# A change to a kernel

A Trainium2 kernel in raw Bass. Each change is traced through the code before it is run; then its result is given, and at the end why.

## The inputs

From the reference program:

~~~python
kernel_name = 'mk_seq_postln_d2_jaxref_r8_ebc5c9'
~~~

The reference program's inputs, by name, type and shape:

~~~text
L0_attn_x: float32 [16, 256, 128]
L0_attn_W_in: float32 [256, 128]
L0_attn_b_in: float32 [256]
L0_attn_conv_w: float32 [256, 1, 4]
L0_attn_conv_b: float32 [256]
L0_attn_W_x: float32 [64, 256]
L0_attn_b_x: float32 [64]
L0_attn_W_dt: float32 [64, 256]
L0_attn_b_dt: float32 [64]
L0_attn_A_log: float32 [64]
L0_attn_D_mat: float32 [64, 256]
L0_attn_W_out: float32 [128, 256]
L0_attn_b_out: float32 [128]
L0_ffn_router_gate: float32 [8, 128]
L0_ffn_w_gate: float32 [8, 512, 128]
L0_ffn_router_up: float32 [8, 128]
L0_ffn_w_up: float32 [8, 512, 128]
L0_ffn_router_down: float32 [8, 512]
L0_ffn_w_down: float32 [8, 128, 512]
L1_attn_ln_gamma: float32 [128]
L1_attn_ln_beta: float32 [128]
L1_attn_W_in: float32 [512, 128]
L1_attn_conv_w: float32 [256, 1, 4]
L1_attn_conv_b: float32 [256]
L1_attn_W_out: float32 [128, 256]
L1_attn_A: float32 [16, 16]
L1_attn_Bm: float32 [16, 256]
L1_attn_Cm: float32 [16, 256]
L1_ffn_Wqkv: float32 [6, 128, 3072]
L1_ffn_q_scale: float32 [6, 64]
L1_ffn_k_scale: float32 [6, 64]
L1_ffn_Wo: float32 [6, 1024, 128]
L1_ffn_ln_g: float32 [6, 128]
L1_ffn_ln_b: float32 [6, 128]
L1_ffn_W1: float32 [6, 128, 682]
L1_ffn_b1: float32 [6, 682]
L1_ffn_W2: float32 [6, 341, 128]
L1_ffn_b2: float32 [6, 128]
~~~

## The kernel

This version passes the check below. Parts that the changes do not touch are left out, as marked.

~~~python
from contextlib import ExitStack
import numpy as np
import concourse.bass as bass
from concourse import mybir
F32 = mybir.dt.float32
BF16 = mybir.dt.bfloat16
I32 = mybir.dt.int32
U32 = mybir.dt.uint32
ALU = mybir.AluOpType
ACT = mybir.ActivationFunctionType
AX = mybir.AxisListType
NSEQ, L, D, P = 16, 256, 128, 128
T = L // P
DI = 256
CI = DI // P
TAPS = 4
S0, S1 = 64, 16
NE, FI = 8, 512
CF = FI // P
# ... lines 20 to 23 left out
HALF = D // 2
HC = 3
EPS = 1e-5
ROUNDS = 3
RS = 1 + 4 * ROUNDS
VRS = 3 + 3 * ROUNDS
MAGIC = float(0x5F3759DF)
class Steps:
    def __init__(self, ctx, nc, name, steps):
        self.sem = ctx.enter_context(nc.semaphore(name))
        self.index, k = {}, 0
        for s in steps.split():
            s, _, m = s.partition("*")
            k += int(m or 1)
            self.index[s] = k
        self.per = k
    def passed(self, n):
        return n * self.per
    def at(self, step, n, back=0):
        return n * self.per + (self.index[step] - back)
def later(n):
    return not isinstance(n, int) or n > 0
def each_sequence(eng, body):
    body(0)
    with eng.Fori(1, NSEQ) as s:
        body(s)
def at_rest(eng):
    eng.nop(nofuse=True)
def newton_rsqrt(eng, st, n, step, y, var, h, t):
    def own(k):
        count = st.at(step, n, RS - k)
        if not isinstance(count, int) or count > 0:
            eng.wait_ge(st.sem, count)
            at_rest(eng)
    own(0)
    eng.tensor_scalar(h, var, -0.5, 0.0, ALU.mult, ALU.add).then_inc(st.sem, 1)
    for r in range(ROUNDS):
        if r:
            own(1 + 4 * r)
        eng.tensor_tensor(t, y, y, ALU.mult).then_inc(st.sem, 1)
        own(2 + 4 * r)
        eng.tensor_tensor(t, t, h, ALU.mult).then_inc(st.sem, 1)
        own(3 + 4 * r)
        eng.tensor_scalar(t, t, 1.0, 1.5, ALU.mult, ALU.add).then_inc(st.sem, 1)
        own(4 + 4 * r)
        eng.tensor_tensor(y, y, t, ALU.mult).then_inc(st.sem, 1)
def vector_rsqrt(v, st, n, step, y, var, h, t):
    def own(k):
        v.wait_ge(st.sem, st.at(step, n, VRS - k))
    own(0)
    v.tensor_scalar(y.bitcast(I32), var.bitcast(I32), 1, None, ALU.logical_shift_right).then_inc(st.sem, 1)
    v.tensor_scalar(h, var, -0.5, None, ALU.mult).then_inc(st.sem, 1)
    own(1)
    v.tensor_scalar(y.bitcast(I32), y.bitcast(I32), -1.0, MAGIC, ALU.mult, ALU.add).then_inc(st.sem, 1)
    for r in range(ROUNDS):
        own(3 + 3 * r)
        v.tensor_tensor(t, y, y, ALU.mult).then_inc(st.sem, 1)
        own(4 + 3 * r)
        v.tensor_tensor(t, t, h, ALU.mult).then_inc(st.sem, 1)
        own(5 + 3 * r)
        v.scalar_tensor_tensor(y, t, 1.5, y, ALU.add, ALU.mult).then_inc(st.sem, 1)
def layernorm_stats(v, st, n, src, stats, mv, step_in):
    for t in range(T):
        v.bn_stats(stats[:, t, :], src(t)).then_inc(st.sem, 1)
    v.wait_ge(st.sem, st.at(step_in + "bn", n))
    at_rest(v)
    for t in range(T):
        v.bn_aggr(mv[:, t, :], stats[:, t, :]).then_inc(st.sem, 1)
def rsqrt_seed(v, st, n, pre, var, bits):
    v.tensor_scalar(bits, var, 1, None, ALU.logical_shift_right).then_inc(st.sem, 1)
    v.wait_ge(st.sem, st.at(pre + "sh", n))
    v.tensor_scalar(bits, bits, -1.0, MAGIC, ALU.mult, ALU.add).then_inc(st.sem, 1)
def program(nc, I, out):
    top = ExitStack()
    with top:
        X = top.enter_context(nc.sbuf_tensor("X", [P, NSEQ, T, D], F32))
        ident = top.enter_context(nc.sbuf_tensor("ident", [P, P], F32))
        ssm_phase(nc, I, X, ident)
        moe_phase(nc, I, X, ident)
        ssm2_phase(nc, I, X, ident)
        transformer_phase(nc, I, X, ident, out)
def tools(nc):
    ctx = ExitStack()
    def sb(name, shape, dt=F32):
        return ctx.enter_context(nc.sbuf_tensor(name, shape, dt))
    def ps(name, shape, dt=F32):
        return ctx.enter_context(nc.psum_tensor(name, shape, dt))
# ... lines 111 to 288 stand in the diff
        wg = sb("b_wg", [P, NE, FI])
        wu = sb("b_wu", [P, NE, FI])
        wd = sb("b_wd", [P, CF, NE * D])
        rgu = sb("b_rgu", [P, 2 * NE])
        rd = sb("b_rd", [P, CF, NE])
        iota = sb("b_iota", [P, NE])
        xst = [sb(f"b_xst{i}", [P, L]) for i in range(2)]
        xT = sb("b_xT", [P, L])
        lg = sb("b_lg", [P, 3 * T, NE])
        mx = sb("b_mx", [P, 3 * T, 8])
        ix = sb("b_ix", [P, 3 * T, 8], U32)
        ixf = sb("b_ixf", [P, 3 * T, 8])
        df = sb("b_df", [P, 3 * T])
        ex = sb("b_ex", [P, 3 * T])
        sm = sb("b_sm", [P, 3 * T])
        pr = sb("b_pr", [P, 2, 3 * T])
        oh = sb("b_oh", [P, 3 * T, NE])
        o2 = sb("b_o2", [P, 3 * T, NE])
        cb = sb("b_cb", [P, 3 * T, NE])
        xc = sb("b_xc", [P, T, 2 * NE, D])
        xcT = [sb(f"b_xcT{i}", [P, 2 * NE, L]) for i in range(2)]
        sig = sb("b_sig", [P, CF * L])
        it = sb("b_it", [P, CF, L])
        acc = sb("b_acc", [P, T, D])
        stats = sb("b_stats", [P, T, 6])
        mv = sb("b_mv", [P, T, 2])
        ve = sb("b_ve", [P, T])
        y = sb("b_y", [P, T])
        h = sb("b_h", [P, T])
        tt = sb("b_t", [P, T])
        pg = ps("b_pg", [P, CF * L])
        pu = ps("b_pu", [P, CF * L])
        pd = ps("b_pd", [P, NE * D])
        pm = [ps("b_pm0", [P, 512]), ps("b_pm1", [P, 512])]
        pdown = [pg, pd]
        loaded = ctx.enter_context(nc.semaphore("b_loaded"))
        route = "mx*{0} ix*{0} xf df sm p0 p1 oh*{0} o2*{0} cb"
        pr_ = Steps(ctx, nc, "b_pe_r", f"xt lg ct*{2 * NE}")
        vr = Steps(ctx, nc, "b_dve_r", "lc " + route.format(2 * T) + f" xc*{T * 2 * NE}")
        ar = Steps(ctx, nc, "b_act_r", f"xT ex ctc*{2 * NE}")
        gr = Steps(ctx, nc, "b_pool_r", "st")
        pm_ = Steps(ctx, nc, "b_pe_m", "g*2 u ld d0 d1")
        vm = Steps(ctx, nc, "b_dve_m", "gu lc " + route.format(T) + f" acc0*{NE} acc1*{NE} bn*2 ag*2 ve nw*{VRS} out*2")
        am_ = Steps(ctx, nc, "b_act_m", "sig*2 ex")
        LOADS = 6
        block = ctx.enter_context(nc.Block())
        def passes(run, eng):
            run((0, 0), None)
            run((1, 1), (0, 0))
            with eng.Fori(0, (NSEQ - 2) // 2) as i:
                for p in range(2):
                    n = 2 * i + (2 + p)
                    run((n, p), (n - 1, 1 - p))
            run(None, (NSEQ - 1, 1))
        @block.sync
        def _(e):
            for dst, src in [(rgu[:, :], I["b_rgu"]), (iota[:, :], I["iota"]), (rd[:, :, :], I["b_rd"]),
                             (wg[:, :, :], I["b_wg"]), (wu[:, :, :], I["b_wu"]), (wd[:, :, :], I["b_wd"])]:
                e.dma_start(dst, src).then_inc(loaded, 16)
        @block.gpsimd
        def _(e):
            def run(R, M):
                if R:
                    n, p = R
                    if not isinstance(n, int) or n >= 2:
                        e.wait_ge(vm.sem, vm.at("acc1", n - 2))
                        at_rest(e)
                    e.tensor_copy(xst[p][:, :], X[:, n, :, :].rearrange("p t d -> p (t d)")).then_inc(gr.sem, 1)
            passes(run, e)
        @block.vector
        def _(e):
            e.wait_ge(loaded, 16 * LOADS)
            def top2(st, act, n, a, b):
                e.wait_ge(st.sem, st.at("lc", n))
                at_rest(e)
# ... lines 364 to 366 left out
                at_rest(e)
# ... lines 368 to 371 left out
                e.tensor_tensor(df[:, a:b], mx[:, a:b, 1], mx[:, a:b, 0], ALU.subtract).then_inc(st.sem, 1)
                e.wait_ge(act.sem, act.at("ex", n))
                e.tensor_scalar(sm[:, a:b], ex[:, a:b], 1.0, None, ALU.add).then_inc(st.sem, 1)
                e.wait_ge(st.sem, st.at("sm", n))
                e.reciprocal(pr[:, 0, a:b], sm[:, a:b]).then_inc(st.sem, 1)
                e.wait_ge(st.sem, st.at("p0", n))
                e.tensor_tensor(pr[:, 1, a:b], pr[:, 0, a:b], ex[:, a:b], ALU.mult).then_inc(st.sem, 1)
                e.wait_ge(st.sem, st.at("p1", n))
                for j in range(a, b):
                    e.tensor_scalar(oh[:, j, :], iota[:, :], ixf[:, j, 0:1], pr[:, 0, j:j + 1], ALU.is_equal, ALU.mult)\
                        .then_inc(st.sem, 1)
                for j in range(a, b):
                    e.tensor_scalar(o2[:, j, :], iota[:, :], ixf[:, j, 1:2], pr[:, 1, j:j + 1], ALU.is_equal, ALU.mult)\
                        .then_inc(st.sem, 1)
                e.wait_ge(st.sem, st.at("o2", n))
                e.tensor_tensor(cb[:, a:b, :], oh[:, a:b, :], o2[:, a:b, :], ALU.add).then_inc(st.sem, 1)
                e.wait_ge(st.sem, st.at("cb", n))
            def run(R, M):
                if R:
                    n, p = R
                    e.wait_ge(pr_.sem, pr_.at("lg", n))
                    e.tensor_copy(lg[:, 0:2 * T, :], pm[1][:, 0:2 * T * NE].rearrange("p (j n) -> p j n", n=NE))\
                        .then_inc(vr.sem, 1)
                    top2(vr, ar, n, 0, 2 * T)
                    for x in range(2 * NE):
                        for t in range(T):
                            j = 2 * t + x // NE
                            e.tensor_scalar(xc[:, t, x, :], xst[p][:, t * D:(t + 1) * D], cb[:, j, x % NE:x % NE + 1],
                                            None, ALU.mult).then_inc(vr.sem, 1)
                if M:
# ... lines 402 to 404 left out
                    e.tensor_tensor(it[:, :, :].rearrange("p c l -> p (c l)"), pu[:, :], sig[:, :], ALU.mult).then_inc(vm.sem, 1)
# ... lines 406 to 409 left out
                    for t in range(T):
                        e.wait_ge(pm_.sem, pm_.at(f"d{t}", m))
                        for x in range(NE):
                            if x:
                                e.wait_ge(vm.sem, vm.at(f"acc{t}", m, NE - x))
                            e.scalar_tensor_tensor(acc[:, t, :], pdown[t][:, x * D:(x + 1) * D], cb[:, 2 * T + t, x:x + 1],
                                                   acc[:, t, :] if x else xst[p][:, t * D:(t + 1) * D],
                                                   ALU.mult, ALU.add).then_inc(vm.sem, 1)
                    e.wait_ge(vm.sem, vm.at("acc1", m))
                    layernorm_stats(e, vm, m, lambda t: acc[:, t, :], stats, mv, "")
                    e.wait_ge(vm.sem, vm.at("ag", m))
                    e.tensor_scalar(ve[:, :], mv[:, :, 1], EPS, None, ALU.add).then_inc(vm.sem, 1)
                    vector_rsqrt(e, vm, m, "nw", y[:, :], ve[:, :], h[:, :], tt[:, :])
                    e.wait_ge(vm.sem, vm.at("nw", m))
                    for t in range(T):
                        e.tensor_scalar(X[:, m, t, :], acc[:, t, :], mv[:, t, 0:1], y[:, t:t + 1], ALU.subtract, ALU.mult)\
# ... lines 426 to 428 left out
        def _(e):
            def run(R, M):
                if R:
                    n, p = R
                    e.wait_ge(pr_.sem, pr_.at("xt", n))
                    e.activation(xT[:, :], pm[0][:, 0:L], ACT.Copy).then_inc(ar.sem, 1)
                    e.wait_ge(vr.sem, vr.at("df", n))
                    e.activation(ex[:, 0:2 * T], df[:, 0:2 * T], ACT.Exp).then_inc(ar.sem, 1)
                if M:
                    m, q = M
                    for j in range(2):
                        e.wait_ge(pm_.sem, pm_.at("g", m, 1 - j))
                        if j == 0 and later(m):
                            e.wait_ge(vm.sem, vm.at("gu", m - 1))
                        e.activation(sig[:, j * 512:(j + 1) * 512], pg[:, j * 512:(j + 1) * 512], ACT.Silu).then_inc(am_.sem, 1)
                if R:
                    for x in range(2 * NE):
                        e.wait_ge(pr_.sem, pr_.at("ct", n, 2 * NE - 1 - x))
                        e.activation(xcT[p][:, x, :], pm[x % 2][:, 0:L], ACT.Copy).then_inc(ar.sem, 1)
                if M:
                    e.wait_ge(vm.sem, vm.at("df", m))
                    e.activation(ex[:, 2 * T:3 * T], df[:, 2 * T:3 * T], ACT.Exp).then_inc(am_.sem, 1)
            passes(run, e)
        @block.tensor
        def _(e):
            e.wait_ge(loaded, 16 * LOADS)
            def run(R, M):
                def r_xt():
                    if R:
                        n, p = R
                        e.wait_ge(gr.sem, gr.at("st", n))
                        if later(n):
                            e.wait_ge(ar.sem, ar.at("ctc", n - 1))
                        for t in range(T):
                            m = e.transpose(pm[0][:, t * P:(t + 1) * P], xst[p][:, t * P:(t + 1) * P], ident[:, :])
# ... lines 464 to 474 left out
                def r_ct(a, b):
                    if R:
                        n, p = R
                        for x in range(a, b):
                            e.wait_ge(vr.sem, vr.at("xc", n, T * (2 * NE - 1 - x)))
                            if x >= 2:
                                e.wait_ge(ar.sem, ar.at("ctc", n, 2 * NE + 1 - x))
                            for t in range(T):
                                m = e.transpose(pm[x % 2][:, t * P:(t + 1) * P], xc[:, t, x, :], ident[:, :])
                            m.then_inc(pr_.sem, 1)
                def m_experts(r, a, b):
                    if M:
                        m, p = M
                        w, o = ((wg, pg), (wu, pu))[r]
                        if a == 0:
                            if r == 0:
                                e.wait_ge(ar.sem, ar.at("ctc", m))
                                if later(m):
                                    e.wait_ge(vm.sem, vm.at("acc0", m - 1))
                            elif later(m):
# ... lines 495 to 512 left out
                def m_down(t):
                    if M:
                        m, p = M
                        if t and later(m):
# ... lines 517 to 538 left out
def ssm2_phase(nc, I, X, ident):
    ctx, sb, ps = tools(nc)
    NK = 8
    with ctx:
# ... lines 543 to 547 left out
        wot = sb("c_wot", [P, CI, D])
# ... lines 549 to 559 left out
        res = sb("c_res", [P, T, D])
        stats = sb("c_stats", [P, T, 6])
        mv = sb("c_mv", [P, 2, T, 2])
        ve = sb("c_ve", [P, 2, T])
        y = sb("c_y", [P, 2, T])
        h = sb("c_h", [P, T])
        tt = sb("c_t", [P, T])
        px = ps("c_px", [P, 512])
        pc = ps("c_pc", [P, CI, L])
        pz = ps("c_pz", [P, CI, L])
# ... lines 570 to 572 left out
        loaded = ctx.enter_context(nc.semaphore("c_loaded"))
        vset = ctx.enter_context(nc.semaphore("c_vset"))
        pset = ctx.enter_context(nc.semaphore("c_pset"))
        gset = ctx.enter_context(nc.semaphore("c_gset"))
        pe = Steps(ctx, nc, "c_pe", f"xt v conv z dbl*{NK} k y")
        va = Steps(ctx, nc, "c_va", f"Ibn*2 Iag*2 Ive Ish Isd xh*2 v0 hd*{NK} ad*{NK} kc ky res bn*2 ag*2 ve sh sd out*2"
                   .replace(f"hd*{NK} ad*{NK}", " ".join(f"hd{k} ad{k}" for k in range(NK))))
        aa = Steps(ctx, nc, "c_aa", "xn sg*2 sz")
        ga = Steps(ctx, nc, "c_ga", f"Irs*{RS} rs*{RS}")
        LOADS = 9
        block = ctx.enter_context(nc.Block())
        @block.sync
        def _(e):
            for dst, src in [(winT[:, :], I["c_winT"]), (winu[:, :, :], I["c_winu"]),
# ... lines 587 to 589 left out
                e.dma_start(dst, src).then_inc(loaded, 16)
        @block.gpsimd
        def _(e):
            e.memset(xn[:, 0:TAPS - 1], 0.0).then_inc(gset, 1)
            def sequence(s):
                e.wait_ge(va.sem, va.at("Isd", s))
                at_rest(e)
                newton_rsqrt(e, ga, s, "Irs", y[:, 0, :], ve[:, 0, :], h[:, :], tt[:, :])
                e.wait_ge(va.sem, va.at("sd", s))
                e.wait_ge(ga.sem, ga.at("Irs", s))
                at_rest(e)
                newton_rsqrt(e, ga, s, "rs", y[:, 1, :], ve[:, 1, :], h[:, :], tt[:, :])
            each_sequence(e, sequence)
        @block.vector
        def _(e):
            e.wait_ge(loaded, 16 * LOADS)
            for k in range(TAPS):
                e.tensor_tensor(wc[:, k, :], winT[:, 0:DI], cwb[:, k, :], ALU.mult).then_inc(vset, 1)
            e.wait_ge(pset, 1)
            e.tensor_copy(bw[:, :], po[:, 0:S1]).then_inc(vset, 1)
            for k in range(1, NK):
                e.wait_ge(pset, k + 1)
                e.tensor_copy(am[:, k, :, :], pst[0][:, 0:2 * S1].rearrange("p (a b) -> p a b", a=2)).then_inc(vset, 1)
            e.wait_ge(vset, TAPS + NK)
            def sequence(s):
                layernorm_stats(e, va, s, lambda t: X[:, s, t, :], stats, mv[:, 0, :, :], "I")
                e.wait_ge(va.sem, va.at("Iag", s))
                e.tensor_scalar(ve[:, 0, :], mv[:, 0, :, 1], EPS, None, ALU.add).then_inc(va.sem, 1)
                e.wait_ge(va.sem, va.at("Ive", s))
                rsqrt_seed(e, va, s, "I", ve[:, 0, :].bitcast(I32), y[:, 0, :].bitcast(I32))
                e.wait_ge(ga.sem, ga.at("Irs", s))
                for t in range(T):
                    e.tensor_scalar(xh[:, t, :], X[:, s, t, :], mv[:, 0, t, 0:1], y[:, 0, t:t + 1], ALU.subtract, ALU.mult)\
                        .then_inc(va.sem, 1)
                e.wait_ge(pe.sem, pe.at("v", s))
                e.tensor_copy(st[0][:, :], po[0:S1, 0:L]).then_inc(va.sem, 1)
                for k in range(NK):
                    a, b, d = st[k % 2], st[(k + 1) % 2], 1 << k
                    e.wait_ge(va.sem, va.at(f"ad{k - 1}" if k else "v0", s))
                    e.tensor_copy(b[:, 0:d], a[:, 0:d]).then_inc(va.sem, 1)
                    e.wait_ge(pe.sem, pe.at("dbl", s, NK - 1 - k))
                    e.tensor_tensor(b[:, d:L], pst[k % 2][:, 0:L - d], a[:, d:L], ALU.add).then_inc(va.sem, 1)
                e.wait_ge(aa.sem, aa.at("sg", s))
                e.wait_ge(pe.sem, pe.at("k", s))
                e.tensor_tensor(yT[:, :, :], pk[:, :, :], sg[:, :, :], ALU.add).then_inc(va.sem, 1)
                e.wait_ge(va.sem, va.at("kc", s))
                e.wait_ge(aa.sem, aa.at("sz", s))
                e.tensor_tensor(yT[:, :, :], yT[:, :, :], sz[:, :, :], ALU.mult).then_inc(va.sem, 1)
                e.wait_ge(pe.sem, pe.at("y", s))
                e.scalar_tensor_tensor(res[:, :, :], X[:, s, :, :], 2.0, po[:, 0:L].rearrange("p (t d) -> p t d", t=T),
                                       ALU.mult, ALU.add).then_inc(va.sem, 1)
                e.wait_ge(va.sem, va.at("res", s))
                layernorm_stats(e, va, s, lambda t: res[:, t, :], stats, mv[:, 1, :, :], "")
                e.wait_ge(va.sem, va.at("ag", s))
                e.tensor_scalar(ve[:, 1, :], mv[:, 1, :, 1], EPS, None, ALU.add).then_inc(va.sem, 1)
                e.wait_ge(va.sem, va.at("ve", s))
                rsqrt_seed(e, va, s, "", ve[:, 1, :].bitcast(I32), y[:, 1, :].bitcast(I32))
                e.wait_ge(ga.sem, ga.at("rs", s))
                for t in range(T):
                    e.tensor_scalar(X[:, s, t, :], res[:, t, :], mv[:, 1, t, 0:1], y[:, 1, t:t + 1], ALU.subtract, ALU.mult)\
                        .then_inc(va.sem, 1)
            each_sequence(e, sequence)
        @block.scalar
        def _(e):
            e.wait_ge(loaded, 16 * LOADS)
            e.wait_ge(gset, 1)
            def sequence(s):
                e.wait_ge(pe.sem, pe.at("xt", s))
                e.activation(xn[:, TAPS - 1:], px[:, 0:L], ACT.Identity, bias=gb[:, 1:2], scale=gb[:, 0:1]).then_inc(aa.sem, 1)
                e.wait_ge(pe.sem, pe.at("conv", s))
                for c in range(CI):
                    e.activation(sg[:, c, :], pc[:, c, :], ACT.Silu, bias=cvb[:, c:c + 1]).then_inc(aa.sem, 1)
                e.wait_ge(pe.sem, pe.at("z", s))
                e.activation(sz[:, :, :], pz[:, :, :], ACT.Sigmoid).then_inc(aa.sem, 1)
            each_sequence(e, sequence)
        @block.tensor
        def _(e):
            e.wait_ge(loaded, 16 * LOADS)
# ... lines 668 to 670 left out
            for k in range(1, NK):
                if k > 1:
                    e.wait_ge(vset, TAPS + k)
                e.matmul(pst[0][:, 0:S1], am[:, k - 1, 1, :], am[:, k - 1, 0, :], start=True, stop=True)
                e.matmul(pst[0][:, S1:2 * S1], am[:, k - 1, 0, :], am[:, k - 1, 1, :], start=True, stop=True).then_inc(pset, 1)
            e.wait_ge(vset, TAPS + NK)
            def sequence(s):
                e.wait_ge(va.sem, va.at("xh", s))
                for t in range(T):
                    m = e.transpose(px[:, t * P:(t + 1) * P], xh[:, t, :], ident[:, :])
                m.then_inc(pe.sem, 1)
                e.wait_ge(aa.sem, aa.at("xn", s))
                e.matmul(po[0:S1, 0:L], bw[:, :], xn[:, TAPS - 1:], start=True, stop=True).then_inc(pe.sem, 1)
                for c in range(CI):
                    for k in range(TAPS):
                        m = e.matmul(pc[:, c, :], wc[:, k, c * P:(c + 1) * P], xn[:, k:k + L], start=k == 0, stop=k == TAPS - 1)
                m.then_inc(pe.sem, 1)
                for c in range(CI):
                    m = e.matmul(pz[:, c, :], winT[:, DI + c * P:DI + (c + 1) * P], xn[:, TAPS - 1:], start=True, stop=True)
                m.then_inc(pe.sem, 1)
                for k in range(NK):
                    e.wait_ge(va.sem, va.at(f"ad{k - 1}" if k else "v0", s))
                    at_rest(e)
                    e.matmul(pst[k % 2][:, 0:L - (1 << k)], am[:, k, 1, :], st[k % 2][:, 0:L - (1 << k)], start=True, stop=True)\
                        .then_inc(pe.sem, 1)
                e.wait_ge(va.sem, va.at(f"ad{NK - 1}", s))
                for c in range(CI):
                    m = e.matmul(pk[:, c, :], cm[:, c * P:(c + 1) * P], st[NK % 2][:, :], start=True, stop=True)
                m.then_inc(pe.sem, 1)
                e.wait_ge(va.sem, va.at("ky", s))
                for t in range(T):
                    for c in range(CI):
                        m = e.matmul(po[:, t * P:(t + 1) * P], yT[:, c, t * P:(t + 1) * P], wot[:, c, :], start=c == 0, stop=c == CI - 1)
                m.then_inc(pe.sem, 1)
            each_sequence(e, sequence)
def transformer_phase(nc, I, X, ident, out):
    ctx, sb, ps = tools(nc)
    ORDER = [1, 3, 5, 7, 0, 2, 4, 6]
    N = HEADS * HD
    with ctx:
# ... lines 711 to 717 left out
        ones = sb("ones", [1, P])
# ... lines 719 to 745 left out
        stats = sb("stats", [P, T, 6])
        mv = sb("mv", [P, T, 2])
        ve = sb("ve", [P, T])
# ... lines 749 to 765 left out
        sem = {k: ctx.enter_context(nc.semaphore(k)) for k in
# ... lines 767 to 773 left out
        va = Steps(ctx, nc, "dve_a", "rd0 rd1 mn0 r0sh r0sd qn0 cs0 sn0*2 qn1 cs1 sn1*2 rd2 rd3 mn1 r1sh r1sd "
                   "qn2 cs2 sn2*2 qn3 cs3 sn3*2")
        ga = Steps(ctx, nc, "pool_a", f"st rt0*{RS} ad0 ad1 rt1*{RS} ad2 ad3")
        pb = Steps(ctx, nc, "pe_b", "s0 pt0 s1 pv0 pt1 s2 pv1 pt2 s3 pv2 pt3 pv3 wo")
# ... lines 778 to 818 left out
        def _(e):
            for dst, src in [(tab[:, :, :, :], I["tab"]), (mask[:, :], I["mask"]), (ones[:, :], I["ones"])]:
                e.dma_start(dst, src).then_inc(sem["const_loaded"], 16)
            def load(l, which):
                if which == "a":
                    e.dma_start(rows[:, :, :], I["rows"][l, :, :, :].to_broadcast([P, 4, HD])).then_inc(sem["rows_loaded"], 16)
                    e.dma_start(wqkv[:, :], I["wqkv"][l, :, :]).then_inc(sem["wqkv_loaded"], 16)
                elif which == "b":
                    e.dma_start(wo[:, :, :], I["wo"][l, :, :, :]).then_inc(sem["wo_loaded"], 16)
                else:
                    e.dma_start(w1[:, :, :], I["w1"][l, :, :, :]).then_inc(sem["mlp_loaded"], 16)
                    e.dma_start(w2[:, :, :], I["w2"][l, :, :, :]).then_inc(sem["mlp_loaded"], 16)
                    e.dma_start(vec[:, :], I["vec"][l, :, :]).then_inc(sem["mlp_loaded"], 16)
                    e.dma_start(b2[:, :], I["b2"][l, :, :]).then_inc(sem["mlp_loaded"], 16)
            def run(A, B, C, nxt):
# ... lines 834 to 838 left out
                if B and B[3] is not None:
                    if later(B[0]):
                        e.wait_ge(pb.sem, pb.at("wo", B[0] - 1))
# ... lines 842 to 846 left out
                if A:
                    n, s, par, l = A
                    if not layer0["now"] or not isinstance(n, int) or n >= 2:
                        e.wait_ge(pb.sem, pb.at("pv3", n - 2))
# ... lines 851 to 857 left out
            e.wait_ge(sem["end_v"], 4 + 3 * NSEQ * T)
            e.dma_start(out, X[:, :, :, :]).then_inc(sem["stored"], 16)
            e.wait_ge(sem["stored"], 16)
        @block.gpsimd
        def _(e):
# ... lines 863 to 867 left out
            def run(A, B, C, nxt):
                if A:
                    n, s, par, l = A
                    if later(n):
                        e.wait_ge(pa.sem, pa.at("xt", n - 1))
                    at_rest(e)
                    e.tensor_copy(xin[:, :], X[:, s, :, :].rearrange("p t d -> p (t d)")).then_inc(ga.sem, 1)
                if C:
                    n, s, par, l = C
                    e.wait_ge(vb.sem, vb.at("xa", n))
                    if later(n):
                        e.wait_ge(pc.sem, pc.at("xt", n - 1))
                    at_rest(e)
                    e.tensor_copy(yin[:, :], X[:, s, :, :].rearrange("p t d -> p (t d)")).then_inc(gc.sem, 1)
                def add(u):
                    if A:
# ... lines 884 to 886 left out
                        e.tensor_tensor(rot[u % 2][:, :], rot[u % 2][:, :], m2[u % 2][:, :, :].rearrange("p h d -> p (h d)"),
                                        ALU.add).then_inc(ga.sem, 1)
                def roots(t):
                    if A:
                        n = A[0]
                        e.wait_ge(va.sem, va.at(f"r{t}sd", n))
# ... lines 893 to 895 left out
                if C:
                    e.wait_ge(vc.sem, vc.at("sd", C[0]))
# ... lines 898 to 905 left out
            e.wait_ge(sem["end_v"], 4 + 2 * NSEQ * T)
# ... lines 907 to 992 left out
                        e.wait_ge(vc.sem, vc.at("ag", c))
                        e.tensor_scalar(ve[:, :], mv[:, :, 1], EPS, None, ALU.add).then_inc(vc.sem, 1)
                        e.wait_ge(vc.sem, vc.at("ve", c))
# ... lines 996 to 998 left out
                        e.wait_ge(gc.sem, gc.at("rs", C[0]))
# ... lines 1000 to 1040 left out
            e.wait_ge(vc.sem, vc.at("add", DEPTH * NSEQ - 1))
# ... lines 1042 to 1114 left out
                    e.wait_ge(pc.sem, pc.at("xt", C[0]))
# ... lines 1116 to 1144 left out
                    e.wait_ge(pa.sem, pa.at("xt", nxt[0]))
# ... lines 1146 to 1235 left out
                        e.wait_ge(vb.sem, vb.at("xa", b - 1))
# ... lines 1237 to 1271 left out
                        e.wait_ge(vc.sem, vc.at("add", c - 1))
# ... lines 1273 to 1279 left out
                    e.wait_ge(sc.sem, sc.at("sh", c))
# ... lines 1281 to 1412 left out
def kernel(**inputs):
# ... lines 1414 to 1417 left out
    I = {k: nc.dram_tensor("in_" + k, v.shape, mybir.dt.from_np(v.dtype), kind="ExternalInput").ap() for k, v in arrays.items()}
# ... lines 1419 to 1422 left out
~~~

## The check

Each version is built for the chip and then run in the instruction-level simulator with its race detector on. The run must end, and the outputs must be finite and agree with the reference within bounds. A version can fail by a data race, a semaphore race, a deadlock, NaN or inf, wrong values, a read of memory that it has not written, or a refusal by the build. The simulator fills memory that was never written with NaN and refuses most reads of bytes that still belong to an earlier tile. The race detector takes semaphore waits and drains, with what follows from them, as order. Queue order serves between TensorE's matmuls and transposes, except in the row-tile case below; on another engine it does not order a compute instruction's write after an earlier compute instruction's read, whatever the distance. It also counts as data races, when nothing orders them, two engines on one PSUM bank and 32-partition quadrant, reads included; two matmuls from different row tiles of one tiling mode into one bank and quadrant; and two Pool instructions in which different Q7 cores both read or both write the same 16 partitions, the cores being counted from each operand's start partition. A wait on an engine's compute instruction covers its earlier compute instructions. Most reads of SBUF or PSUM bytes last written under another tensor's name are refused, padding included.

## Change 1, to the kernel above

~~~diff
--- before.py
+++ after.py
@@ -111,178 +111,234 @@
     return ctx, sb, ps
 def ssm_phase(nc, I, X, ident):
     ctx, sb, ps = tools(nc)
+    NP = NSEQ // 2
+    GS = NSEQ // 2
     with ctx:
         win = sb("a_win", [P, CI, D])
         wxd = sb("a_wxd", [P, CI, 2 * S0])
         cw = sb("a_cw", [P, CI, TAPS])
         bias_in = sb("a_bias_in", [P, CI, 2])
-        svec = sb("a_svec", [S0, 3])
+        svec = sb("a_svec", [P, 3])
         dmt = sb("a_dmt", [P, CI, S0])
         wot = sb("a_wot", [P, CI, D])
-        bout = sb("a_bout", [1, D])
+        bout = sb("a_bout", [P, D])
         ind = sb("a_ind", [TAPS + 1, L])
-        ones = sb("a_ones", [1, P])
         scaled = sb("a_scaled", [P, CI, TAPS, 2 * S0])
         bsc = sb("a_bsc", [P, CI, TAPS + 1])
         fused = sb("a_fused", [P, TAPS, 2 * S0])
         beta = sb("a_beta", [TAPS + 1, 2 * S0])
-        wzo = sb("a_wzo", [S0, D])
-        aneg = sb("a_aneg", [S0, 2])
-        ealog = sb("a_ealog", [S0, 1])
-        xst = sb("a_xst", [P, 2, L])
-        xpad = sb("a_xpad", [P, 2, TAPS - 1 + L])
-        pre = sb("a_pre", [S0, 4, L])
-        dt_ = sb("a_dt", [S0, L])
-        dA = sb("a_dA", [S0, L])
-        wx = sb("a_wx", [S0, L])
-        om = sb("a_om", [S0, L])
-        dbx = sb("a_dbx", [S0, L])
-        z = sb("a_z", [S0, 2, L])
-        res = sb("a_res", [P, T, D])
-        stats = sb("a_stats", [P, T, 6])
-        mv = sb("a_mv", [P, T, 2])
-        ve = sb("a_ve", [P, T])
-        y = sb("a_y", [P, T])
-        h = sb("a_h", [P, T])
-        tt = sb("a_t", [P, T])
-        pf = ps("a_pf", [P, 512])
-        pb = ps("a_pb", [TAPS + 1, 512])
-        px = ps("a_px", [P, 512])
-        pu = ps("a_pu", [S0, 512])
-        pz = ps("a_pz", [P, 512])
+        const = sb("a_const", [P, 2, L])
+        wzo = sb("a_wzo", [P, D])
+        ealog = sb("a_ealog", [P, 3])
+        xpad = [sb(f"a_xpad{i}", [P, 2, TAPS - 1 + L]) for i in range(2)]
+        pre = [sb(f"a_pre{i}", [P, 4, L]) for i in range(2)]
+        dA = [sb(f"a_dA{i}", [P, L]) for i in range(2)]
+        ux = [sb(f"a_ux{i}", [P, L]) for i in range(2)]
+        om = [sb(f"a_om{i}", [P, L]) for i in range(2)]
+        z = [sb(f"a_z{i}", [P, L]) for i in range(2)]
+        res = sb("a_res", [P, NSEQ, T, D])
+        stats = sb("a_stats", [P, NSEQ * T, 6])
+        mv = sb("a_mv", [P, NSEQ * T, 2])
+        ve = sb("a_ve", [P, NSEQ * T])
+        y = sb("a_y", [P, NSEQ * T])
+        h = sb("a_h", [P, GS * T])
+        tt = sb("a_t", [P, GS * T])
+        px = [ps(f"a_px{i}", [P, 2, L]) for i in range(2)]
+        pu = [ps(f"a_pu{i}", [P, 2, L]) for i in range(2)]
+        pz = [[ps(f"a_pz{i}{q}", [P, 512]) for q in range(2)] for i in range(2)]
         loaded = ctx.enter_context(nc.semaphore("a_loaded"))
-        xl = ctx.enter_context(nc.semaphore("a_xl"))
+        xl = [ctx.enter_context(nc.semaphore(f"a_xl{i}")) for i in range(4)]
         pset = ctx.enter_context(nc.semaphore("a_pset"))
         vset = ctx.enter_context(nc.semaphore("a_vset"))
         aset = ctx.enter_context(nc.semaphore("a_aset"))
         gset = ctx.enter_context(nc.semaphore("a_gset"))
-        pe = Steps(ctx, nc, "a_pe", "xt u y")
-        va = Steps(ctx, nc, "a_va", "pre rel wx om dbx scan res bn*2 ag*2 ve sh sd out*2")
-        aa = Steps(ctx, nc, "a_aa", "xpad abs exp ln dA")
-        ga = Steps(ctx, nc, "a_ga", f"stage rs*{RS}")
-        LOADS = 11
+        biased = ctx.enter_context(nc.semaphore("a_biased"))
+        pt = Steps(ctx, nc, "a_pe_t", "xt")
+        pu_ = Steps(ctx, nc, "a_pe_u", "u")
+        py = Steps(ctx, nc, "a_pe_y", "y")
+        xa = Steps(ctx, nc, "a_act_x", "xpad")
+        aa = Steps(ctx, nc, "a_act", "abs exp ln dA")
+        va = Steps(ctx, nc, "a_dve", "pre ux dt om dbx scan")
+        vr = Steps(ctx, nc, "a_dve_r", "res*2 bn*4 ag*4")
+        vn = Steps(ctx, nc, "a_dve_n", f"ve rs*{VRS} out*{GS * T}")
+        LOADS = 12
+        PREP = CI * (TAPS + 2)
         block = ctx.enter_context(nc.Block())
         @block.sync
         def _(e):
+            e.dma_start(X[:, 0:4, :, :], I["x"][:, 0:4, :, :]).then_inc(xl[0], 16)
             for dst, src in [(ident[:, :], I["ident"]), (win[:, :, :], I["a_win"]), (wxd[:, :, :], I["a_wxd"]),
-                             (cw[:, :, :], I["a_cw"]), (bias_in[:, :, :], I["a_bias_in"]), (svec[:, :], I["a_svec"]),
-                             (dmt[:, :, :], I["a_dmt"]), (wot[:, :, :], I["a_wot"]), (bout[:, :], I["a_bout"]),
-                             (ind[:, :], I["ind"]), (ones[:, :], I["ones"])]:
+                             (cw[:, :, :], I["a_cw"]), (bias_in[:, :, :], I["a_bias_in"]),
+                             (svec[0:S0, :], I["a_svec"]), (svec[S0:P, :], I["a_svec"]),
+                             (dmt[:, :, :], I["a_dmt"]), (wot[:, :, :], I["a_wot"]),
+                             (bout[:, :], I["a_bout"].to_broadcast([P, D])), (ind[:, :], I["ind"])]:
                 e.dma_start(dst, src).then_inc(loaded, 16)
-            e.dma_start(X[:, :, :, :], I["x"]).then_inc(xl, 16)
+            for s in range(4, NSEQ, 4):
+                e.dma_start(X[:, s:s + 4, :, :], I["x"][:, s:s + 4, :, :]).then_inc(xl[s // 4], 16)
         @block.gpsimd
         def _(e):
-            e.memset(xpad[:, :, 0:TAPS - 1], 0.0).then_inc(gset, 1)
-            e.wait_ge(xl, 16)
-            def sequence(s):
-                if later(s):
-                    e.wait_ge(pe.sem, pe.passed(s))
-                at_rest(e)
-                e.tensor_copy(xst[:, 0, :], X[:, s, :, :].rearrange("p t d -> p (t d)")).then_inc(ga.sem, 1)
-                e.wait_ge(va.sem, va.at("sd", s))
-                at_rest(e)
-                newton_rsqrt(e, ga, s, "rs", y[:, :], ve[:, :], h[:, :], tt[:, :])
-            each_sequence(e, sequence)
+            for i in range(2):
+                e.memset(xpad[i][:, :, 0:TAPS - 1], 0.0).then_inc(gset, 1)
+            e.wait_ge(loaded, 16 * (LOADS - 1))
+            for s in range(NSEQ):
+                e.wait_ge(xl[s // 4], 16)
+                e.tensor_tensor(res[:, s, :, :], X[:, s, :, :], bout[:, :].unsqueeze(1).to_broadcast([P, T, D]), ALU.add)\
+                    .then_inc(biased, 1)
         @block.vector
         def _(e):
-            e.wait_ge(loaded, 16 * LOADS)
+            e.wait_ge(loaded, 16 * (LOADS - 1))
             for c in range(CI):
                 for k in range(TAPS):
                     e.tensor_scalar(scaled[:, c, k, :], wxd[:, c, :], cw[:, c, k:k + 1], None, ALU.mult).then_inc(vset, 1)
                 e.tensor_scalar(bsc[:, c, 0:TAPS], cw[:, c, :], bias_in[:, c, 0:1], None, ALU.mult).then_inc(vset, 1)
                 e.tensor_copy(bsc[:, c, TAPS:TAPS + 1], bias_in[:, c, 1:2]).then_inc(vset, 1)
             e.wait_ge(pset, 1)
-            e.tensor_copy(fused[:, :, :], pf[:, :].rearrange("p (k m) -> p k m", k=TAPS)).then_inc(vset, 1)
-            e.tensor_copy(beta[:, :], pb[:, 0:2 * S0]).then_inc(vset, 1)
+            e.tensor_copy(fused[:, :, :], pz[0][0][:, :].rearrange("p (k m) -> p k m", k=TAPS)).then_inc(vset, 1)
+            e.tensor_copy(beta[:, :], pz[0][1][0:TAPS + 1, 0:2 * S0]).then_inc(vset, 1)
+            e.tensor_copy(wzo[:, :], pz[1][0][:, 0:D]).then_inc(vset, 1)
+            e.wait_ge(aset, 1)
+            e.tensor_scalar(ealog[:, 1:2], ealog[:, 0:1], -1.0, None, ALU.mult).then_inc(vset, 1)
+            e.reciprocal(ealog[:, 2:3], ealog[:, 0:1]).then_inc(vset, 1)
             e.wait_ge(pset, 2)
-            e.tensor_copy(wzo[:, :], pf[0:S0, 0:D]).then_inc(vset, 1)
-            e.wait_ge(aset, 1)
-            e.tensor_scalar(aneg[:, 0:1], ealog[:, :], -1.0, None, ALU.mult).then_inc(vset, 1)
-            e.wait_ge(vset, CI * (TAPS + 2) + 4)
-            e.reciprocal(aneg[:, 1:2], aneg[:, 0:1]).then_inc(vset, 1)
-            e.wait_ge(vset, CI * (TAPS + 2) + 5)
-            def sequence(s):
-                e.wait_ge(pe.sem, pe.at("u", s))
-                if later(s):
-                    e.wait_ge(aa.sem, aa.passed(s))
-                e.tensor_scalar(pre[:, 0, :], pu[:, 0:L], svec[:, 0:1], None, ALU.add).then_inc(va.sem, 1)
-                e.wait_ge(aa.sem, aa.at("ln", s))
-                e.scalar_tensor_tensor(dt_[:, :], pre[:, 0, :], 0.0, pre[:, 3, :], ALU.max, ALU.add).then_inc(va.sem, 1)
-                e.tensor_scalar(wx[:, :], pu[:, L:2 * L], svec[:, 1:2], aneg[:, 1:2], ALU.add, ALU.mult).then_inc(va.sem, 1)
-                e.wait_ge(aa.sem, aa.at("dA", s))
-                e.tensor_scalar(om[:, :], dA[:, :], -1.0, 1.0, ALU.mult, ALU.add).then_inc(va.sem, 1)
-                e.wait_ge(va.sem, va.at("om", s))
-                e.tensor_tensor(dbx[:, :], om[:, :], wx[:, :], ALU.mult).then_inc(va.sem, 1)
-                e.wait_ge(va.sem, va.at("dbx", s))
-                e.tensor_tensor_scan(z[:, 0, :], dA[:, :], dbx[:, :], 0.0, ALU.mult, ALU.add).then_inc(va.sem, 1)
-                e.wait_ge(pe.sem, pe.at("y", s))
-                e.tensor_tensor(res[:, :, :], X[:, s, :, :], pz[:, 0:L].rearrange("p (t d) -> p t d", t=T), ALU.add)\
-                    .then_inc(va.sem, 1)
-                e.wait_ge(va.sem, va.at("res", s))
-                layernorm_stats(e, va, s, lambda t: res[:, t, :], stats, mv, "")
-                e.wait_ge(va.sem, va.at("ag", s))
-                e.tensor_scalar(ve[:, :], mv[:, :, 1], EPS, None, ALU.add).then_inc(va.sem, 1)
-                e.wait_ge(va.sem, va.at("ve", s))
-                rsqrt_seed(e, va, s, "", ve[:, :].bitcast(I32), y[:, :].bitcast(I32))
-                e.wait_ge(ga.sem, ga.at("rs", s))
-                for t in range(T):
-                    e.tensor_scalar(X[:, s, t, :], res[:, t, :], mv[:, t, 0:1], y[:, t:t + 1], ALU.subtract, ALU.mult)\
-                        .then_inc(va.sem, 1)
-            each_sequence(e, sequence)
+            for a in range(2):
+                e.tensor_scalar(const[:, a, :], pz[1][1][:, a * L:(a + 1) * L], svec[:, a:a + 1], None, ALU.add).then_inc(vset, 1)
+            e.wait_ge(vset, PREP + 7)
+            def state(p):
+                i = p % 2
+                e.wait_ge(pu_.sem, pu_.at("u", p))
+                if p >= 2:
+                    e.wait_ge(aa.sem, aa.at("abs", p - 2))
+                e.tensor_tensor(pre[i][:, 0, :], pu[i][:, 0, :], const[:, 0, :], ALU.add).then_inc(va.sem, 1)
+                e.tensor_tensor(ux[i][:, :], pu[i][:, 1, :], const[:, 1, :], ALU.add).then_inc(va.sem, 1)
+            def scan(p):
+                i = p % 2
+                e.wait_ge(aa.sem, aa.at("ln", p))
+                e.scalar_tensor_tensor(pre[i][:, 0, :], pre[i][:, 0, :], 0.0, pre[i][:, 3, :], ALU.max, ALU.add).then_inc(va.sem, 1)
+                e.wait_ge(aa.sem, aa.at("dA", p))
+                e.tensor_scalar(om[i][:, :], dA[i][:, :], -1.0, ealog[:, 2:3], ALU.add, ALU.mult).then_inc(va.sem, 1)
+                e.wait_ge(va.sem, va.at("om", p))
+                e.tensor_tensor(ux[i][:, :], ux[i][:, :], om[i][:, :], ALU.mult).then_inc(va.sem, 1)
+                e.wait_ge(va.sem, va.at("dbx", p))
+                if p >= 2:
+                    e.wait_ge(py.sem, py.at("y", p - 2))
+                e.tensor_tensor_scan(z[i][:, :], dA[i][:, :], ux[i][:, :], 0.0, ALU.mult, ALU.add).then_inc(va.sem, 1)
+            def finish(p):
+                i = p % 2
+                e.wait_ge(biased, 2 * p + 2)
+                e.wait_ge(py.sem, py.at("y", p))
+                for q in range(2):
+                    s = 2 * p + q
+                    e.tensor_tensor(res[:, s, :, :], res[:, s, :, :], pz[i][q][:, 0:L].rearrange("p (t d) -> p t d", t=T), ALU.add)\
+                        .then_inc(vr.sem, 1)
+                for q in range(2):
+                    e.wait_ge(vr.sem, vr.at("res", p, 1 - q))
+                    for t in range(T):
+                        s = 2 * p + q
+                        e.bn_stats(stats[:, s * T + t, :], res[:, s, t, :]).then_inc(vr.sem, 1)
+                e.wait_ge(vr.sem, vr.at("bn", p))
+                for j in range(2 * T):
+                    e.bn_aggr(mv[:, 2 * T * p + j, :], stats[:, 2 * T * p + j, :]).then_inc(vr.sem, 1)
+            def normal(g):
+                a, b = g * GS * T, (g + 1) * GS * T
+                e.wait_ge(vr.sem, vr.at("ag", (g + 1) * GS // 2 - 1))
+                e.tensor_scalar(ve[:, a:b], mv[:, a:b, 1], EPS, None, ALU.add).then_inc(vn.sem, 1)
+                vector_rsqrt(e, vn, g, "rs", y[:, a:b], ve[:, a:b], h[:, :], tt[:, :])
+                e.wait_ge(vn.sem, vn.at("rs", g))
+                for j in range(a, b):
+                    e.tensor_scalar(X[:, j // T, j % T, :], res[:, j // T, j % T, :], mv[:, j, 0:1], y[:, j:j + 1],
+                                    ALU.subtract, ALU.mult).then_inc(vn.sem, 1)
+            for p in range(NP):
+                state(p)
+                if p:
+                    finish(p - 1)
+                scan(p)
+                if p == NP // 2:
+                    e.wait_ge(pt.sem, pt.at("xt", NP // 2 - 1))
+                    normal(0)
+            finish(NP - 1)
+            normal(1)
         @block.scalar
         def _(e):
-            e.wait_ge(loaded, 16 * LOADS)
-            e.activation(ealog[:, :], svec[:, 2:3], ACT.Exp).then_inc(aset, 1)
-            e.wait_ge(gset, 1)
-            e.wait_ge(vset, CI * (TAPS + 2) + 5)
-            def sequence(s):
-                e.wait_ge(pe.sem, pe.at("xt", s))
-                e.activation(xpad[:, 0, TAPS - 1:], px[:, 0:L], ACT.Copy).then_inc(aa.sem, 1)
-                e.wait_ge(va.sem, va.at("pre", s))
-                e.activation(pre[:, 1, :], pre[:, 0, :], ACT.Abs).then_inc(aa.sem, 1)
-                e.wait_ge(aa.sem, aa.at("abs", s))
-                e.activation(pre[:, 2, :], pre[:, 1, :], ACT.Exp, scale=-1.0).then_inc(aa.sem, 1)
-                e.wait_ge(aa.sem, aa.at("exp", s))
-                e.activation(pre[:, 3, :], pre[:, 2, :], ACT.Ln, bias=1.0).then_inc(aa.sem, 1)
-                e.wait_ge(va.sem, va.at("rel", s))
-                e.activation(dA[:, :], dt_[:, :], ACT.Exp, scale=aneg[:, 0:1]).then_inc(aa.sem, 1)
-            each_sequence(e, sequence)
+            e.preload_act_table_set("natural_log_exp_and_others")
+            e.wait_ge(loaded, 16 * (LOADS - 1))
+            e.activation(ealog[:, 0:1], svec[:, 2:3], ACT.Exp).then_inc(aset, 1)
+            e.wait_ge(gset, 2)
+            e.wait_ge(vset, PREP + 7)
+            def padded(p):
+                e.wait_ge(pt.sem, pt.at("xt", p))
+                if p >= 2:
+                    e.wait_ge(pu_.sem, pu_.at("u", p - 2))
+                e.activation(xpad[p % 2][:, :, TAPS - 1:], px[p % 2][:, :, :], ACT.Copy).then_inc(xa.sem, 1)
+            padded(0)
+            for p in range(NP):
+                i = p % 2
+                if p + 1 < NP:
+                    padded(p + 1)
+                e.wait_ge(va.sem, va.at("pre", p))
+                e.activation(pre[i][:, 1, :], pre[i][:, 0, :], ACT.Abs).then_inc(aa.sem, 1)
+                e.wait_ge(aa.sem, aa.at("abs", p))
+                e.activation(pre[i][:, 2, :], pre[i][:, 1, :], ACT.Exp, scale=-1.0).then_inc(aa.sem, 1)
+                e.wait_ge(aa.sem, aa.at("exp", p))
+                e.activation(pre[i][:, 3, :], pre[i][:, 2, :], ACT.Ln, bias=1.0).then_inc(aa.sem, 1)
+                e.wait_ge(va.sem, va.at("dt", p))
+                if p >= 2:
+                    e.wait_ge(va.sem, va.at("scan", p - 2))
+                e.activation(dA[i][:, :], pre[i][:, 0, :], ACT.Exp, scale=ealog[:, 1:2]).then_inc(aa.sem, 1)
         @block.tensor
         def _(e):
-            e.wait_ge(loaded, 16 * LOADS)
-            e.wait_ge(vset, CI * (TAPS + 2))
+            e.wait_ge(loaded, 16 * (LOADS - 1))
+            e.wait_ge(vset, PREP)
             for k in range(TAPS):
                 for c in range(CI):
-                    e.matmul(pf[:, k * P:(k + 1) * P], win[:, c, :], scaled[:, c, k, :], start=c == 0, stop=c == CI - 1)
+                    e.matmul(pz[0][0][:, k * P:(k + 1) * P], win[:, c, :], scaled[:, c, k, :], start=c == 0, stop=c == CI - 1)
             for c in range(CI):
-                m = e.matmul(pb[:, 0:2 * S0], bsc[:, c, :], wxd[:, c, :], start=c == 0, stop=c == CI - 1)
+                e.matmul(pz[0][1][0:TAPS + 1, 0:2 * S0], bsc[:, c, :], wxd[:, c, :], start=c == 0, stop=c == CI - 1)
+            for q in range(2):
+                for c in range(CI):
+                    m = e.matmul(pz[1][0][q * S0:(q + 1) * S0, 0:D], dmt[:, c, :], wot[:, c, :], start=c == 0, stop=c == CI - 1)
             m.then_inc(pset, 1)
-            e.wait_ge(vset, CI * (TAPS + 2) + 2)
-            for c in range(CI):
-                m = e.matmul(pf[0:S0, 0:D], dmt[:, c, :], wot[:, c, :], start=c == 0, stop=c == CI - 1)
+            e.wait_ge(vset, PREP + 2)
+            for a in range(2):
+                for q in range(2):
+                    m = e.matmul(pz[1][1][q * S0:(q + 1) * S0, a * L:(a + 1) * L], beta[:, a * S0:(a + 1) * S0], ind[:, :],
+                                 start=True, stop=True)
             m.then_inc(pset, 1)
-            e.wait_ge(vset, CI * (TAPS + 2) + 3)
-            def sequence(s):
-                e.wait_ge(ga.sem, ga.at("stage", s))
-                if later(s):
-                    e.wait_ge(aa.sem, aa.passed(s))
+            def flip(p):
+                e.wait_ge(xl[p // 2], 16)
+                if p >= 2:
+                    e.wait_ge(xa.sem, xa.at("xpad", p - 2))
+                for q in range(2):
+                    for t in range(T):
+                        m = e.transpose(px[p % 2][:, q, t * P:(t + 1) * P], X[:, 2 * p + q, t, :], ident[:, :])
+                m.then_inc(pt.sem, 1)
+            def project(p):
+                e.wait_ge(xa.sem, xa.at("xpad", p))
+                if p >= 2:
+                    e.wait_ge(va.sem, va.at("ux", p - 2))
+                for a in range(2):
+                    for k in range(TAPS):
+                        for q in range(2):
+                            m = e.matmul(pu[p % 2][q * S0:(q + 1) * S0, a, :], fused[:, k, a * S0:(a + 1) * S0],
+                                         xpad[p % 2][:, q, k:k + L], start=k == 0, stop=k == TAPS - 1)
+                m.then_inc(pu_.sem, 1)
+            def readout(p):
+                e.wait_ge(va.sem, va.at("scan", p))
+                if p >= 2:
+                    e.wait_ge(vr.sem, vr.at("res", p - 2))
                 for t in range(T):
-                    m = e.transpose(px[:, t * P:(t + 1) * P], xst[:, 0, t * P:(t + 1) * P], ident[:, :])
-                m.then_inc(pe.sem, 1)
-                e.wait_ge(aa.sem, aa.at("xpad", s))
-                for a in range(2):
-                    o = pu[:, a * L:(a + 1) * L]
-                    for k in range(TAPS):
-                        e.matmul(o, fused[:, k, a * S0:(a + 1) * S0], xpad[:, 0, k:k + L], start=k == 0, stop=False)
-                    m = e.matmul(o, beta[:, a * S0:(a + 1) * S0], ind[:, :], start=False, stop=True)
-                m.then_inc(pe.sem, 1)
-                e.wait_ge(va.sem, va.at("scan", s))
-                for t in range(T):
-                    o = pz[:, t * P:(t + 1) * P]
-                    e.matmul(o, z[:, 0, t * P:(t + 1) * P], wzo[:, :], start=True, stop=False)
-                    m = e.matmul(o, ones[:, :], bout[:, :], start=False, stop=True)
-                m.then_inc(pe.sem, 1)
-            each_sequence(e, sequence)
+                    for q in range(2):
+                        m = e.matmul(pz[p % 2][q][:, t * P:(t + 1) * P], z[p % 2][q * S0:(q + 1) * S0, t * P:(t + 1) * P],
+                                     wzo[q * S0:(q + 1) * S0, :], start=True, stop=True)
+                m.then_inc(py.sem, 1)
+            flip(0)
+            e.wait_ge(vset, PREP + 7)
+            for p in range(NP):
+                if p + 1 < NP:
+                    flip(p + 1)
+                project(p)
+                if p:
+                    readout(p - 1)
+            readout(NP - 1)
 def moe_phase(nc, I, X, ident):
     ctx, sb, ps = tools(nc)
     with ctx:
~~~

### Trace

**Step 1, the hunk in order.**
- New `NP = GS = 8`. `svec`, `bout`, `wzo` and `ealog` grow to 128 partitions, `ones` and `aneg` go, `const` is added.
- `xpad`, `pre`, `dA`, `ux`, `om`, `z` are doubled by pair parity; `res`, `stats`, `mv`, `ve`, `y` cover all sequences.
- PSUM becomes `px`×2, `pu`×2, `pz`×4.
- Semaphores: `xl` split in four, `biased` added, PE/ACT/DVE `Steps` split.
- Sync loads `X` in quarters. Pool adds `bout` into `res`. DVE gets `state`, `scan`, `finish`, `normal`. ACT gets `padded` and a table preload. PE gets `flip`, `project`, `readout`.

**Step 2, load count.** `LOADS = 12`, yet the waits use `16 * (LOADS - 1)` = 176. The list holds ident, win, wxd, cw, bias_in, svec twice, dmt, wot, bout, ind: 11 transfers, 176. Every wait asks for the full total, so no subset can meet it. Each `xl[i]` has one transfer and a wait for 16. `flip(p)` uses `xl[p // 2]`, and sequences 2p and 2p+1 lie in quarter p//2; p=7 gives `xl[3]`.

**Step 3, setup counts.** DVE makes 2·(4+1+1) = 12 = `PREP`, then fused 13, beta 14, wzo 15, negated ealog 16, reciprocal 17, const 18 and 19. `PREP + 7` = 19 agrees. PE waits 14 before reading `beta` and writing `pz[1][1]`. DVE reads `wzo` from `pz[1][0]`, another bank. First `pset` comes after all three setup products, second after const. DVE needs `aset` 1, which ACT gives after the loads only. There is no cycle, since PE's second `pset` needs only 14.

**Step 4, PSUM size and groups.** Each tensor holds 2 KiB per partition: 2+2+4 = 8 banks, exactly all. In `project`, does the q=1 start clear q=0's partial sum? The outputs are partitions 0–63 and 64–127, different quadrants, and the Trainium skill's PSUM page keeps zero regions per bank and quadrant. The a=1 start comes only after the a=0 groups have ended. Const and wzo groups also finish before the next start there.

**Step 5, row tiles.** `readout` uses `z[64q:64q+64]` with `wzo` on the same partitions. Row tile 0 writes `pz[i][0]`, row tile 64 writes `pz[i][1]`, so the two never share a bank. Const used row 0 in `pz[1][1]` before `readout(1)` uses row 64 there, but DVE's const copy waited for `pset` 2 and PE waited for 19. The setup products in `pz[0][*]` are likewise closed by `pset` and `vset`.

**Step 6, arithmetic.** The old product was (1−dA)·u·(−1/e). The new one is `(dA + -1.0) * ealog[:, 2:3]`, (dA−1)/e, times u: equal. `const[a]` carries beta·ind plus `svec[:, a]`, the terms formerly added by matmul and scalar. Both halves of `svec` are loaded, and both halves of `wzo` are written by q=0 and q=1. The bias now reaches `res` from Pool, where `bout` is added once.

**Step 7, DVE buffers, trips 0, 2, 7.** `state(2)` writes `pre[0][:, 0]`, which ACT's dA(0) also read, while the printed wait names only abs(0). Is dA(0) open? `scan(0)` earlier waited for `aa.at("dA", 0)`, so it is closed. `ux[0]` was read by DVE's own scan(0), and queue order does not serve there. `state(2)` waits for u(2); PE ran `readout(0)` before `project(2)`, and that waited for `va.at("scan", 0)`. The chain closes it, and for p=7 likewise through `readout(5)`. `om[i]` was read by dbx(p−2), whose completion was waited before scan. `z[i]` waits for y(p−2). `dt` in place waits for ln, after abs.

**Step 8, ACT buffers.** `pre[1]`'s earlier reader is exp(p−2), waited before ln. `pre[2]`'s is ln(p−2), which DVE's dt awaited and ACT awaited in turn. `pre[3]`'s is dt(p−2), awaited by ACT. `dA[i]` has readers om and scan, and `va.at("scan", p - 2)` closes both. `xpad[p%2]` waits for u(p−2). Its padding comes from the two memsets, `gset` 2.

**Step 9, PE overwrites.** `px` waits for xpad(p−2), `pu` for ux(p−2), which follows pre. `pz` waits for `vr.at("res", p-2)`, the second of two reads. So no bank is read and written at once.

**Step 10, finish and normal.** `biased` 2p+2 covers both sequences, for p=7: 16. `vr` per pair is 2+4+4 = 10, matching the emission order; bn waits for res, aggr for all four bn. `normal(0)` asks for ag of pair 3, emitted by `finish(3)` in trip 4 before `normal(0)`. `vn` is 1+12+16 = 29; `vector_rsqrt` emits 3+9 = 12, and own(0) resolves to ve. Slices 0:16 match `h` and `tt` of 16. For g=1, waits on `rs` of g=0 have already closed `h` and `tt`.

**Step 11, X written while read?** `normal(0)` writes sequences 0–7. Pool's reads are covered by `biased` 8, PE's by `pt.at("xt", 3)` = 4, flips 0–3. Flip 5 runs ahead but reads sequences 10–11. `normal(1)` has y(7), later than flip(7) on PE, and `biased` 16. The X loads are ordered before the writes through `biased`.

**Step 12, deadlock.** PE in trip p does flip(p+1), which needs xpad(p−1); project(p) needs xpad(p) and ux(p−2); readout(p−1) needs scan(p−1). ACT's padded(p+1) needs xt(p+1) and u(p−1). DVE's state(p) needs u(p), and finish(p−1) needs y(p−1), whose scan lies in the previous trip. All needs point backwards. The last trip skips flip and padded together, then `readout(7)` meets `finish(7)`.

**Step 13, legality and space.** Pool touches SBUF only, all operands starting at partition 0, so core shares agree. Each DVE operation has at most one PSUM input. Matmul outputs start at 0 or 64, with 256 columns at most in `project`. `X` and `res` take 16 KiB each and the rest some tens, far under the limit. The set `natural_log_exp_and_others` holds exp and ln, and the ScalarE page puts copy and abs in every set. The builder methods `unsqueeze` and `preload_act_table_set` are not shown elsewhere in the printed lines, so a small doubt stays.

**Step 14, weighing.** No fault was found. The riskiest new access is the overwrite of `ux[i]` in `state(p)` after DVE's own scan of p−2. It is closed by `e.wait_ge(va.sem, va.at("scan", p))` in `readout`, which PE runs before the `project` whose count DVE awaits. The forecast is a pass.

Verdict before the run: it passes the check (chance of passing: 87 in 100).

### Result

The version passed the check. It also gave the right result on a Trainium2 chip.

## Why change 1 passed

A near version failed with a semaphore race:

~~~text
SemaphoreRace: Pool (I-81) waits for semaphore $101 a_xl >= 32, which can be met by SP (I-64) (incremented it to 32) and also by SP (I-66) (incremented it to 64): on hardware the wait may pass after either.
~~~

From that version to this one:

~~~diff
--- before.py
+++ after.py
@@ -148,5 +148,5 @@
         pz = [[ps(f"a_pz{i}{q}", [P, 512]) for q in range(2)] for i in range(2)]
         loaded = ctx.enter_context(nc.semaphore("a_loaded"))
-        xl = ctx.enter_context(nc.semaphore("a_xl"))
+        xl = [ctx.enter_context(nc.semaphore(f"a_xl{i}")) for i in range(4)]
         pset = ctx.enter_context(nc.semaphore("a_pset"))
         vset = ctx.enter_context(nc.semaphore("a_vset"))
@@ -167,5 +167,5 @@
         @block.sync
         def _(e):
-            e.dma_start(X[:, 0:4, :, :], I["x"][:, 0:4, :, :]).then_inc(xl, 16)
+            e.dma_start(X[:, 0:4, :, :], I["x"][:, 0:4, :, :]).then_inc(xl[0], 16)
             for dst, src in [(ident[:, :], I["ident"]), (win[:, :, :], I["a_win"]), (wxd[:, :, :], I["a_wxd"]),
                              (cw[:, :, :], I["a_cw"]), (bias_in[:, :, :], I["a_bias_in"]),
@@ -175,5 +175,5 @@
                 e.dma_start(dst, src).then_inc(loaded, 16)
             for s in range(4, NSEQ, 4):
-                e.dma_start(X[:, s:s + 4, :, :], I["x"][:, s:s + 4, :, :]).then_inc(xl, 16)
+                e.dma_start(X[:, s:s + 4, :, :], I["x"][:, s:s + 4, :, :]).then_inc(xl[s // 4], 16)
         @block.gpsimd
         def _(e):
@@ -182,5 +182,5 @@
             e.wait_ge(loaded, 16 * (LOADS - 1))
             for s in range(NSEQ):
-                e.wait_ge(xl, 16 * (s // 4 + 1))
+                e.wait_ge(xl[s // 4], 16)
                 e.tensor_tensor(res[:, s, :, :], X[:, s, :, :], bout[:, :].unsqueeze(1).to_broadcast([P, T, D]), ALU.add)\
                     .then_inc(biased, 1)
@@ -254,5 +254,5 @@
                 scan(p)
                 if p == NP // 2:
-                    e.wait_ge(pt.sem, pt.at("xt", NP - 1) if NP // 2 + 1 >= NP else pt.at("xt", NP // 2))
+                    e.wait_ge(pt.sem, pt.at("xt", NP // 2 - 1))
                     normal(0)
             finish(NP - 1)
@@ -305,5 +305,5 @@
             m.then_inc(pset, 1)
             def flip(p):
-                e.wait_ge(xl, 16 * (p // 2 + 1))
+                e.wait_ge(xl[p // 2], 16)
                 if p >= 2:
                     e.wait_ge(xa.sem, xa.at("xpad", p - 2))
~~~

The input loads are where this most easily breaks. `X` now arrives in four transfers, issued from one queue with no wait between them (the first before the 11 constant loads, the other three after), while Pool and PE consume each quarter as it lands. This version gives each quarter its own semaphore: the issue side uses `.then_inc(xl[s // 4], 16)`, and the readers use `e.wait_ge(xl[s // 4], 16)` and `e.wait_ge(xl[p // 2], 16)`. Each semaphore gets exactly one increment of 16, so only that quarter's transfer can meet its wait.

The near version put all four on one `a_xl` and waited for `16 * (s // 4 + 1)`. Its message names Pool waiting for `a_xl >= 32`, which SP (I-64) or SP (I-66) can meet. The count does not say which transfers have landed. The DMA page of the Trainium skill states the same rule for the chip: two DMAs in flight on one semaphore can fill each other's count, so each in-flight slot needs its own.

The other waits hold too. `loaded` is awaited only at 176, the full sum of its 11 transfers. `normal(0)` overwrites sequences 0 to 7 after `pt.at("xt", NP // 2 - 1)`, which is 4, covering flips 0 to 3, the only transposes of those sequences.

The trace in hindsight. The forecast was right. Step 2 decided it: "Each `xl[i]` has one transfer and a wait for 16", together with the full total of 176 on `loaded`. Step 11 closed the early overwrite of `X` with the count 4. Step 7 closed `ux[i]` through scan, readout and project. The closing step ranked that overwrite as the riskiest access and passed over the split loads, a matter of ranking only. Step 13 guessed that `unsqueeze` and `preload_act_table_set` are accepted by the builder; the result settles that doubt.

To carry over. When one load is split into several transfers that are consumed as they land, check that each awaited part has its own semaphore, or that each wait asks for the full total of all transfers on it, or that every transfer on it that the wait does not count is ordered after the wait or after the transfers that it counts.
